# A change to a kernel

A Trainium2 kernel in raw Bass. Each change is traced through the code before it is run; then its result is given, and at the end why.

## The inputs

The reference program's inputs, by name, type and shape:

~~~text
x: float32 [8, 256, 256]
ctx_512: float32 [8, 1601, 64]
L0_xattn_Wq: float32 [2048, 256]
L0_xattn_w_kc_q: float32 [16, 128, 192]
L0_xattn_w_kc_kv: float32 [16, 128, 64]
L0_xattn_W_qr: float32 [16, 192, 64]
L0_xattn_W_kr: float32 [16, 64, 64]
L0_xattn_Wo: float32 [256, 2048]
L0_ffn_W_r: float32 [256, 1]
L0_ffn_b_r: float32 [1]
L0_ffn_W1: float32 [256, 1024]
L0_ffn_b1: float32 [1024]
L0_ffn_W2: float32 [1024, 256]
L0_ffn_b2: float32 [256]
L0_ffn_position_ids: int32 [4, 512]
L0_ffn_cache_position: int32 [512]
L1_xattn_Wq: float32 [256, 256]
L1_xattn_Wkv_expand: float32 [512, 64]
L1_xattn_Wout: float32 [256, 256]
L1_ffn_Wg: float32 [256, 8]
L1_ffn_W1: float32 [8, 256, 352]
L1_ffn_W3: float32 [8, 256, 352]
L1_ffn_W2: float32 [8, 352, 256]
L1_ffn_sw1: float32 [256, 352]
L1_ffn_sw3: float32 [256, 352]
L1_ffn_sw2: float32 [352, 256]
~~~

## The kernel

This version passes the check below. Parts that the changes do not touch are left out, as marked.

~~~python
from contextlib import ExitStack
import numpy as np
import concourse.bass as bass
from concourse import mybir
ALU = mybir.AluOpType
ACT = mybir.ActivationFunctionType
F32 = mybir.dt.float32
F16 = mybir.dt.float16
BF16 = mybir.dt.bfloat16
U32 = mybir.dt.uint32
AX = mybir.AxisListType
P = 128
BF_NP = mybir.dt.np(BF16)
B, S, D = 8, 256, 256
L = 1601
ST = S // P
NT = B * ST
# ... lines 18 to 21 left out
HALF = DCQ // 2
# ... lines 23 to 25 left out
REM = HALF - (P - HALF)
# ... lines 27 to 29 left out
SHIFT_ROWS = 16
# ... lines 31 to 52 left out
    link(nc.vector.scalar_tensor_tensor(out=tmp, in0=var, scalar=EPS, in1=tmp, op0=ALU.add, op1=ALU.mult))
    link(nc.vector.tensor_scalar(tmp, tmp, -0.5, 1.5, ALU.mult, ALU.add))
    link(nc.vector.tensor_tensor(rstd, rstd, tmp, ALU.mult))
def phase_weights(nc, ctx, t, keep):
    def sb(name, shape, dt=F32):
        return ctx.enter_context(nc.sbuf_tensor(name, shape, dt))
    def sem(name):
        return new_semaphore(nc, name)
# ... lines 61 to 71 left out
    w2 = sb("a_w2", [P, H0, DK * DCQ])
# ... lines 73 to 95 left out
    ident = sb("a_ident", [P, P])
# ... lines 97 to 106 left out
    m_scaled, stored = sem("m_scaled"), sem("a_stored")
# ... lines 108 to 119 left out
    with nc.Block() as block:
# ... lines 121 to 294 left out
        def _(dve):
            count = [0]
            def link(ins):
                count[0] += 1
                ins.then_inc(chain, 1)
                dve.wait_ge(chain, count[0])
# ... lines 301 to 320 left out
            def pieces(h, part):
                g, rows = h // 2, w2[:, h, :].rearrange("p (a k) -> p a k", k=HALF)
# ... lines 323 to 380 left out
    def sb(name, shape, dt=F32):
        return ctx.enter_context(nc.sbuf_tensor(name, shape, dt))
    def sem(name):
        return new_semaphore(nc, name)
# ... lines 385 to 419 left out
            def link(ins):
                count[0] += 1
                ins.then_inc(chain, 1)
                dve.wait_ge(chain, count[0])
# ... lines 424 to 467 left out
def phase_attention0(nc, ctx, t, keep):
    def sb(name, shape, dt=F32):
        return ctx.enter_context(nc.sbuf_tensor(name, shape, dt))
    def sem(name):
        return new_semaphore(nc, name)
# ... lines 473 to 498 left out
    psS = [ctx.enter_context(nc.psum_tensor(f"c_psS{i}", [P, 1024], F32)) for i in range(2)]
# ... lines 500 to 514 left out
    sent = [sem(f"sent{i}") for i in range(2)]
    zeroed = sem("c_zeroed")
# ... lines 517 to 529 left out
    def refill_scores(queue, b, g):
        c0, c1 = GROUPS[g][0] * P, min(GROUPS[g][1] * P, L)
        for part, whole in ((kk1, KK1), (kk2, KK2)):
            queue.dma_start(part[:, c0:c1], whole[:, bass.ds(b * L + c0, c1 - c0)]).then_inc(in_kk[g], 16)
# ... lines 534 to 537 left out
    with nc.Block() as block:
        @block.sync
        def _(sp):
# ... lines 541 to 555 left out
            sp.sem_inc(sent[0], 16)
            sp.sem_inc(sent[1], 16)
            def step(n, p, u, last=None, x=None):
# ... lines 559 to 598 left out
                sp.dma_start(t["acc_scr"][n], acc[u % 2][:]).then_inc(sent[u % 2], 16)
# ... lines 600 to 614 left out
            for u in range(2):
                sp.wait_ge(sent[u], 16 + 16 * (H0 // 2))
# ... lines 617 to 620 left out
            for u in range(2):
                sp.wait_ge(sent[u], 16 + 16 * (N // 2))
# ... lines 623 to 632 left out
        def _(pe):
# ... lines 634 to 708 left out
            pe.sem_inc(pv_done, 4)
# ... lines 710 to 772 left out
        def _(act):
            def q_high(p, slot):
                act.wait_ge(qk_full, p + 1)
                for u in range(2):
                    rows = slice(u * DC, (u + 1) * DC)
                    nc.scalar.activation(q1[slot + u][rows, :], psQ[rows, S:2 * S], ACT.Copy).then_inc(qh_done, 1)
            def q_other(p, slot):
                act.wait_ge(qh_done, 4 * p + 2)
                for u in range(2):
                    rows, other = slice(u * DC, (u + 1) * DC), slice((1 - u) * DC, (2 - u) * DC)
                    nc.scalar.activation(q1[slot + u][other, :], q1[slot + u][rows, :], ACT.Copy).then_inc(qh_done, 1)
            def shift_copy(n, slot):
                act.wait_ge(shift_full, n + 1)
                for st in range(ST):
                    last = nc.scalar.activation(q2[slot][0:2 * SHIFT_ROWS, st * P:(st + 1) * P],
                                                shiftT[st * 2 * SHIFT_ROWS:(st + 1) * 2 * SHIFT_ROWS, :], ACT.Copy)
                last.then_inc(shift_done, 1)
            def exp(n, g, slot):
# ... lines 791 to 796 left out
                nc.scalar.activation(prob[g][0:r, 0:w], psS[g % 2][0:r, 0:w], ACT.Exp, bias=keep["ln1024"][0:r, :],
                                     scale=exp_scale[slot][0:r, :]).then_inc(exp_done, 1)
# ... lines 799 to 802 left out
            act.sem_inc(exp_done, 2)
            act.sem_inc(pv_drained, 1)
# ... lines 805 to 810 left out
            with act.Fori(0, N // AHEAD) as j:
                for u in range(AHEAD):
# ... lines 813 to 823 left out
                    act.wait_ge(sent[u % 2], 16 * (2 * j + u // 2) + 16)
                    nc.scalar.activation(acc[u % 2][:].rearrange("p s w -> p (s w)"), psV[:, 0:ST * W],
                                         ACT.Copy).then_inc(pv_drained, 1)
        @block.vector
        def _(dve):
# ... lines 829 to 838 left out
            def add_first(p):
                dve.wait_ge(turnA, 3 * p + 3)
                nc.vector.tensor_tensor(roped[:, 0:2, :].rearrange("p e s -> p (e s)"), psQ[:],
                                        ropeB[:, 0:2, :].rearrange("p e s -> p (e s)"), ALU.add).then_inc(ropedA, 1)
            def turn_second(p):
                dve.wait_ge(qR_full, p + 1)
                for e in range(2):
                    rows, other = slice(e * REM, (e + 1) * REM), slice((1 - e) * REM, (2 - e) * REM)
# ... lines 847 to 851 left out
            def add_second(p):
                dve.wait_ge(turnR, 3 * p + 3)
                nc.vector.tensor_tensor(roped[:, 2, :], psQ[:, 0:S], ropeB[:, 2, :], ALU.add).then_inc(ropedR, 1)
            def q_low(p, slot):
                dve.wait_ge(qh_done, 4 * p + 2)
                for u in range(2):
                    rows = slice(u * DC, (u + 1) * DC)
# ... lines 859 to 884 left out
            for slot in range(AHEAD):
                nc.vector.memset(q2[slot][2 * SHIFT_ROWS:DC, :], 0.0).then_inc(zeroed, 1)
            dve.wait_ge(zeroed, AHEAD)
# ... lines 888 to 953 left out
def phase_project0(nc, ctx, t, keep, x):
    def sb(name, shape, dt=F32):
        return ctx.enter_context(nc.sbuf_tensor(name, shape, dt))
    def sem(name):
        return new_semaphore(nc, name)
# ... lines 959 to 961 left out
    ident = sb("d_ident", [P, P])
# ... lines 963 to 968 left out
    in_c = sem("d_in_c")
# ... lines 970 to 973 left out
    with nc.Block() as block:
# ... lines 975 to 987 left out
        def _(dve):
            def combine(b, u, j):
# ... lines 990 to 992 left out
                nc.vector.tensor_tensor(cs[u][:].rearrange("p s h d -> p h s d"), acc[u][:, :, :, 0:DC],
                                        acc[u][:, :, :, DC:2 * DC], ALU.add).then_inc(chain, 1)
                dve.wait_ge(chain, 4 * b + 2)
                dve.sem_inc(cs_read, 1)
# ... lines 997 to 1004 left out
                dve.sem_inc(cs_ready, 1)
            def add_rows(b):
                for s in range(ST):
                    dve.wait_ge(o_full, 2 * b + s + 3)
                    xt = x[:, bass.ds(2 * b + s, 1), :].rearrange("p o d -> p (o d)")
                    nc.vector.tensor_tensor(xt, xt, psO[s][:, 0:D], ALU.add).then_inc(o_done, 1)
            dve.sem_inc(cs_read, 2)
            dve.sem_inc(o_done, 2)
# ... lines 1013 to 1023 left out
        def _(pe):
            pe.wait_ge(in_c, 16)
            pe.wait_ge(keep["in_wvo"], 16)
            pe.sem_inc(t_full, 8)
            pe.sem_inc(o_full, 2)
# ... lines 1029 to 1048 left out
        def _(act):
            act.dma_start(ident[:], t["ident"]).then_inc(in_c, 16)
            act.dma_start(x[:], t["x"].rearrange("b (s p) d -> p (b s) d", p=P)).then_inc(in_x, 16)
            act.sem_inc(t_done, 4)
            with act.Fori(0, B // 2) as j:
                for u in range(2):
                    b = 2 * j + u
                    for s in range(ST):
                        for half in range(2):
# ... lines 1058 to 1060 left out
                            nc.scalar.activation(
                                cT[s][:, 4 * half:4 * half + 4, :].rearrange("p g c -> p (g c)"),
                                psT[2 * s + half][:], ACT.Copy).then_inc(t_done, 1)
class Norm:
    POOL_TILES = 3
    def __init__(self, nc, ctx, t, x, xn, xT, tag, banks):
        def sb(name, shape, dt=F32):
            return ctx.enter_context(nc.sbuf_tensor(tag + name, shape, dt))
        def sem(name):
            return new_semaphore(nc, tag + name)
        self.nc, self.t, self.x, self.xn, self.xT, self.banks = nc, t, x, xn, xT, banks
        self.ident = sb("n_ident", [P, P])
# ... lines 1073 to 1086 left out
    def sync(self, sp):
        sp.dma_start(self.ident[:], self.t["ident"]).then_inc(self.in_ident, 16)
# ... lines 1089 to 1091 left out
    def vector(self, dve):
        nc = self.nc
        count = [0]
        def link(ins):
            count[0] += 1
            ins.then_inc(self.chain, 1)
            dve.wait_ge(self.chain, count[0])
        link(nc.vector.memset(self.eps[:], EPS))
        layer_norm_stats(dve, nc, self.agg_done, self.x, self.stats, self.agg, NT)
        dve.sem_inc(self.var_ready, 1)
        dve.wait_ge(self.root_ready, 1)
        rstd_refined(nc, link, self.rstd[:], self.root[:], self.agg, self.tmp[:])
        dve.sem_inc(self.rstd_ready, 1)
# ... lines 1105 to 1130 left out
    def scalar_columns(self, act):
        nc = self.nc
        for g in range(NT // 2):
            act.wait_ge(self.full, g + 1)
            nc.scalar.activation(self.xT[:, :, 256 * g:256 * (g + 1)],
                                 self.banks[g % len(self.banks)][:].rearrange("p (c s) -> p c s", c=DK),
                                 ACT.Copy).then_inc(self.done, 1)
CAP = 64
DFF = 1024
FT = DFF // P
# ... lines 1141 to 1143 left out
OUT_OF_RANGE = 16384.0
def phase_ffn0(nc, ctx, t, x, xn, xT):
    def sb(name, shape, dt=F32):
        return ctx.enter_context(nc.sbuf_tensor("e_" + name, shape, dt))
    def sem(name):
        return new_semaphore(nc, "e_" + name)
# ... lines 1150 to 1159 left out
    w2 = sb("w2", [P, FT, D])
    rows = sb("rows", [P, NT * P])
# ... lines 1162 to 1166 left out
    slot = sb("slot", [P, NT])
    base = sb("base", [P, NT])
    gate = sb("gate", [P, NT])
# ... lines 1170 to 1176 left out
    in_c, in_w = sem("in_c"), sem("in_w")
# ... lines 1178 to 1181 left out
    h_full, h_done, y_full, y_done = sem("h_full"), sem("h_done"), sem("y_full"), sem("y_done")
# ... lines 1183 to 1185 left out
    with nc.Block() as block:
        @block.sync
        def _(sp):
            norm.sync(sp)
            sp.dma_start(upper[:], t["upper"]).then_inc(in_c, 16)
            sp.dma_start(iota[:], t["iota"]).then_inc(in_c, 16)
            sp.dma_start(base[:], t["cap_base"]).then_inc(in_c, 16)
            sp.dma_start(wr[:], t["L0_ffn_W_r"].rearrange("(c d) o -> d (c o)", d=P),
                         allow_slow_non_contiguous=True).then_inc(in_c, 16)
            sp.dma_start(br[:], t["L0_ffn_b_r"].partition_broadcast(P)).then_inc(in_c, 16)
            sp.dma_start(b1[:], t["L0_ffn_b1"].rearrange("(f p) -> p f", p=P),
                         allow_slow_non_contiguous=True).then_inc(in_w, 16)
            sp.dma_start(b2[:], t["L0_ffn_b2"].partition_broadcast(P)).then_inc(in_w, 16)
            sp.dma_start(w1[:], t["L0_ffn_W1"].rearrange("(c d) f -> d c f", d=P)).then_inc(in_w, 16)
            sp.dma_start(w2[:], t["L0_ffn_W2"].rearrange("(f p) d -> p f d", p=P)).then_inc(in_w, 16)
# ... lines 1201 to 1204 left out
        def _(dve):
            norm.vector(dve)
            count = [0]
            def link(ins):
                count[0] += 1
                ins.then_inc(chain, 1)
                dve.wait_ge(chain, count[0])
            link(nc.vector.memset(onesf[:], 1.0))
            link(nc.vector.memset(onesb[:], 1.0))
            dve.wait_ge(in_c, 80)
# ... lines 1215 to 1217 left out
            for k in range(NB):
                dve.wait_ge(r_full, k + 1)
                nc.vector.tensor_scalar(rows[:, k * 512:(k + 1) * 512], ps[k][:], br[:, 0:1], None,
                                        ALU.add).then_inc(r_done, 1)
# ... lines 1222 to 1251 left out
            for k in range(SEL_T + 1):
                if k < SEL_T:
                    dve.wait_ge(y_full, k + 1)
                    nc.vector.tensor_tensor(y[:, k, :], ps[k][:, 0:D], b2[:], ALU.add).then_inc(y_done, 1)
                for j in range(max(k - 1, 0) * TPS, k * TPS):
                    dve.wait_ge(b_full, j + 1)
                    nc.vector.scalar_tensor_tensor(out=x[:, j, :], in0=ps[4 + j % 4][:, 0:D],
                                                   scalar=gate[:, j:j + 1], in1=x[:, j, :],
                                                   op0=ALU.mult, op1=ALU.add).then_inc(b_done, 1)
        @block.tensor
        def _(pe):
            def put_back(j):
                pe.wait_ge(y_done, j // TPS + 1)
# ... lines 1265 to 1276 left out
            pe.wait_ge(in_c, 80)
# ... lines 1278 to 1301 left out
            pe.wait_ge(in_w, 64)
# ... lines 1303 to 1313 left out
            for k in range(SEL_T):
# ... lines 1315 to 1317 left out
                mm.then_inc(y_full, 1)
# ... lines 1319 to 1323 left out
        def _(act):
            norm.scalar_root(act)
            norm.scalar_columns(act)
            for g in range(NT // 4):
                act.wait_ge(pt_full, g + 1)
                nc.scalar.activation(pickT[:, 4 * g:4 * g + 4, :].rearrange("p j c -> p (j c)"), ps[4 + g][:],
                                     ACT.Copy).then_inc(pt_done, 1)
            act.wait_ge(in_w, 64)
# ... lines 1332 to 1341 left out
def phase_qkv1(nc, ctx, t, x, xn, xT, qT, kT, v, vm):
    def sb(name, shape, dt=F32):
        return ctx.enter_context(nc.sbuf_tensor("f_" + name, shape, dt))
    def sem(name):
        return new_semaphore(nc, "f_" + name)
# ... lines 1347 to 1355 left out
    in_c, in_wq = sem("in_c"), sem("in_wq")
# ... lines 1357 to 1360 left out
    with nc.Block() as block:
        @block.sync
        def _(sp):
            norm.sync(sp)
            sp.dma_start(wkv[:], t["L1_xattn_Wkv_expand"].rearrange("(c e) d -> e c d", e=P)).then_inc(in_c, 16)
            for b in range(B):
                sp.dma_start(c[:, b * ST:(b + 1) * ST, :],
                             t["ctx_512"][b, 0:S, :].rearrange("(s p) d -> p s d", p=P)).then_inc(in_c, 16)
# ... lines 1369 to 1376 left out
        def _(pe):
            pe.wait_ge(norm.in_ident, 16)
            pe.wait_ge(in_c, 16 * (1 + B))
# ... lines 1380 to 1423 left out
        def _(act):
            norm.scalar_root(act)
            act.wait_ge(a_full, 1)
            nc.scalar.activation(wkvT[:], psA[0][0:DC, :], ACT.Copy).then_inc(a_done, 1)
            for g in range(NQ):
                act.wait_ge(a_full, 2 + g)
                nc.scalar.activation(cT[:, g * 512:(g + 1) * 512], psA[(1 + g) % 3][0:DC, :],
                                     ACT.Copy).then_inc(a_done, 1)
            act.wait_ge(a_full, 2 + NQ)
            nc.scalar.activation(wqT[:].rearrange("p c e -> p (c e)"), psA[(1 + NQ) % 3][:],
                                 ACT.Copy).then_inc(a_done, 1)
            for e in range(DK):
                for g in range(NQ):
                    n = 2 + NQ + e * NQ + g
                    act.wait_ge(a_full, n + 1)
                    nc.scalar.activation(kT[:, e, g * 512:(g + 1) * 512], psA[n % 3][:],
                                         ACT.Copy).then_inc(a_done, 1)
# ... lines 1441 to 1454 left out
def phase_attention1(nc, ctx, t, x, qT, kT, v, vm):
    def sb(name, shape, dt=F32):
        return ctx.enter_context(nc.sbuf_tensor("g_" + name, shape, dt))
    def sem(name):
        return new_semaphore(nc, "g_" + name)
    ident = sb("ident", [P, P])
# ... lines 1461 to 1475 left out
    psS = [ctx.enter_context(nc.psum_tensor(f"g_psS{i}", [P, 1024], F32)) for i in range(2)]
# ... lines 1477 to 1479 left out
    in_c, wo_full, wo_done = sem("in_c"), sem("wo_full"), sem("wo_done")
# ... lines 1481 to 1505 left out
    with nc.Block() as block:
        @block.sync
        def _(sp):
            sp.dma_start(ident[:], t["ident"]).then_inc(in_c, 16)
            sp.dma_start(identb[:], t["identb"]).then_inc(in_c, 16)
            sp.dma_start(causal[:], t["causal"]).then_inc(in_c, 16)
            sp.dma_start(hmask[:], t["hmask"]).then_inc(in_c, 16)
            sp.dma_start(wo[:], t["L1_xattn_Wout"].rearrange("(c e) d -> e c d", e=P)).then_inc(in_c, 16)
            def queries(b, u):
                sp.dma_start(q[u][:], qT[:, :, bass.ds(b * S, S)]).then_inc(in_q[u], 16)
# ... lines 1516 to 1524 left out
        def _(pool):
# ... lines 1526 to 1536 left out
            pool.wait_ge(in_c, 80)
# ... lines 1538 to 1547 left out
        def _(pe):
            def scores(b, k, u):
                js, w, st = unit(k)
                hh = k // 3
                slot = psS[k % 2]
# ... lines 1553 to 1555 left out
                j0, step = js[0], js[1] - js[0]
                for i in range(2):
                    rows = slice(i * 64, (i + 1) * 64)
# ... lines 1559 to 1614 left out
            pe.wait_ge(in_c, 80)
# ... lines 1616 to 1620 left out
            pe.sem_inc(t_full, 1)
            pe.sem_inc(pv_done, 2)
# ... lines 1623 to 1647 left out
        def _(act):
# ... lines 1649 to 1660 left out
            def drain_t(b, k):
# ... lines 1662 to 1664 left out
                nc.scalar.activation(pT[k % 2][:, 1024 - ACT_COLS:], psT[:, 1024 - ACT_COLS:],
                                     ACT.Copy).then_inc(pt_act, 1)
            def copy_r(b, hh):
# ... lines 1668 to 1670 left out
                nc.scalar.activation(rT[:], psX[:, 0:S], ACT.Copy).then_inc(r_copied, 1)
            act.sem_inc(exp_done, 1)
            act.sem_inc(r_copied, 1)
# ... lines 1674 to 1688 left out
        def _(dve):
# ... lines 1690 to 1703 left out
            def reciprocals(b, hh):
# ... lines 1705 to 1708 left out
                nc.vector.tensor_copy(recx[:].rearrange("p s h w -> p (s h) w"),
                                      rec[:].unsqueeze(2).broadcast_to([P, ST * NH, HD])).then_inc(r_ready, 1)
# ... lines 1711 to 1715 left out
            def add(b):
                dve.wait_ge(p_full, b + 1)
                rows = x[:, bass.ds(b * ST, ST), :]
                nc.vector.tensor_tensor(rows, rows, psX[:].rearrange("p (s d) -> p s d", s=ST),
                                        ALU.add).then_inc(p_done, 1)
            dve.wait_ge(wo_full, 1)
            nc.vector.tensor_copy(woT[:].rearrange("p c e -> p (c e)"), psX[:]).then_inc(wo_done, 1)
            dve.sem_inc(pt_done, 1)
            dve.sem_inc(o_done, 1)
            dve.sem_inc(p_done, 1)
# ... lines 1726 to 1743 left out
            with dve.Fori(0, B // 2 - 1) as j:
                batch(2 * j + 1, 1)
                batch(2 * j + 2, 0)
            batch(B - 1, 1)
            normalise(B - 1, 1)
# ... lines 1749 to 1762 stand in the diff
    rank = sb("rank", [P, E1])
    ebase = sb("ebase", [P, E1])
    sw1 = sb("sw1", [P, DK, HID])
    sw3 = sb("sw3", [P, DK, HID])
    sw2 = sb("sw2", [P, FTN, D])
    w1 = [sb(f"w1_{i}", [P, DK, HID]) for i in range(2)]
# ... lines 1769 to 1779 stand in the diff
    tot = sb("tot", [P, NT])
    val = sb("val", [P, NT, E1])
    oh = sb("oh", [P, NT, E1])
    ohb = sb("ohb", [P, NT, E1], BF16)
    cum = sb("cum", [P, NT, E1])
# ... lines 1785 to 1813 stand in the diff
        sp.dma_start(d1[:], a1.rearrange("(c d) f -> d c f", d=P)).then_inc(s, 16)
        sp.dma_start(d3[:], a3.rearrange("(c d) f -> d c f", d=P)).then_inc(s, 16)
        sp.dma_start(d2[:, 0:2, :], a2[0:256, :].rearrange("(c f) d -> f c d", f=P)).then_inc(s, 16)
        sp.dma_start(d2[0:96, 2, :], a2[256:352, :]).then_inc(s, 16)
    with nc.Block() as block:
        @block.sync
        def _(sp):
            norm.sync(sp)
            sp.dma_start(ident[:], t["ident"]).then_inc(in_c, 16)
# ... lines 1823 to 1885 stand in the diff
                for f in ((0,), (1, 2))[part]:
                    f0, fw = FT1[f]
                    slot = psH[f]
                    pe.wait_ge(g_done, FTN * n + f + 1)
                    for k, a in enumerate((a1, a3)):
                        for c in range(DK):
                            mm = pe.matmul(slot[0:fw, k * CAP1:(k + 1) * CAP1], a[:, c, f0:f0 + fw],
                                           moving(c), start=(c == 0), stop=(c == DK - 1))
                    mm.then_inc(h_full, 1)
            def down(n, a2, u):
                for r in range(2):
                    if r == 0:
                        pe.wait_ge(g_done, FTN * n + 6)
                    pe.wait_ge(y_done, 2 * n + r + 1)
                    for f, (_, fw) in enumerate(FT1):
                        mm = pe.matmul(psY[r][:, 0:D], g[u][0:fw, f, r * P:(r + 1) * P], a2[0:fw, f, :],
                                       start=(f == 0), stop=(f == FTN - 1))
# ... lines 1903 to 1909 stand in the diff
                                   start=(c == 0), stop=(c == DK - 1))
            mm.then_inc(l_full, 1)
            pe.wait_ge(in_s, 64)
            def shared(n, i, last):
                moving = (lambda c: xT[:, c, i * CAP1:(i + 1) * CAP1] if isinstance(i, int) else
                          xT[:, c, bass.ds(i * CAP1, CAP1)])
                hidden(n, sw1, sw3, moving, 0)
                if last is not None:
# ... lines 1918 to 1929 stand in the diff
                pe.wait_ge(xt_done, e + 2)
                hidden(HEAD + e, w1[u], w3[u], lambda c: xt[u][:, c, :], 0)
                hidden(HEAD + e, w1[u], w3[u], lambda c: xt[u][:, c, :], 1)
# ... lines 1933 to 1943 left out
            mm.then_inc(cum_full, 1)
            with pe.Fori(1, HEAD // 2) as j:
                for u in range(2):
# ... lines 1947 to 1956 stand in the diff
                last = (n, sw2, n % 2)
            down(*last)
        @block.scalar
        def _(act):
            def silu(n, u, fs=(0, 1, 2)):
                for f in fs:
                    fw = FT1[f][1]
                    act.wait_ge(h_full, FTN * n + f + 1)
# ... lines 1965 to 1982 stand in the diff
            act.wait_ge(l_done, 2)
            nc.scalar.activation(ex[:], ex[:], ACT.Exp).then_inc(ex_ready, 1)
            with act.Fori(0, HEAD // 2) as j:
# ... lines 1986 to 2001 stand in the diff
            def link(ins):
                count[0] += 1
                ins.then_inc(chain, 1)
                dve.wait_ge(chain, count[0])
            def gated(n, u, fs=(0, 1, 2)):
                for f in fs:
                    fw = FT1[f][1]
                    dve.wait_ge(silu_done, FTN * n + f + 1)
                    nc.vector.tensor_tensor(g[u][0:fw, f, :], act_s[u][0:fw, f, :],
                                            psH[f][0:fw, CAP1:2 * CAP1], ALU.mult).then_inc(g_done, 1)
            def add_shared(n, i):
                for r in range(2):
# ... lines 2014 to 2024 stand in the diff
            link(nc.vector.tensor_reduce(top[:], logit[:], AX.X, ALU.max))
            nc.vector.tensor_tensor(ex[:], logit[:], top[:].unsqueeze(2).broadcast_to([P, NT, E1]),
                                    ALU.subtract).then_inc(l_done, 1)
            dve.wait_ge(ex_ready, 1)
            link(nc.vector.tensor_reduce(tot[:], ex[:], AX.X, ALU.add))
            link(nc.vector.tensor_reduce(top[:], ex[:], AX.X, ALU.max))
            link(nc.vector.tensor_tensor(val[:], ex[:], top[:].unsqueeze(2).broadcast_to([P, NT, E1]), ALU.is_ge))
            link(nc.vector.tensor_tensor(val[:], val[:], rank[:].unsqueeze(1).broadcast_to([P, NT, E1]), ALU.mult))
            link(nc.vector.tensor_reduce(pos[:], val[:], AX.X, ALU.max))
            link(nc.vector.tensor_tensor(oh[:], val[:], pos[:].unsqueeze(2).broadcast_to([P, NT, E1]),
# ... lines 2035 to 2041 stand in the diff
            gated(1, 1, (0,))
            add_shared(0, 0)
            gated(1, 1, (1, 2))
            dve.wait_ge(cum_full, 1)
            link(nc.vector.tensor_tensor(cum[:].rearrange("p t e -> p (t e)"), psR[:, 0:NT * E1],
                                         oh[:].rearrange("p t e -> p (t e)"), ALU.mult))
            link(nc.vector.tensor_reduce(pos[:], cum[:], AX.X, ALU.add))
            link(nc.vector.tensor_scalar(keepm[:], pos[:], CAP1 + 0.5, None, ALU.is_lt))
# ... lines 2050 to 2057 stand in the diff
            with dve.Fori(1, HEAD // 2) as j:
                for u in range(2):
                    n = 2 * j + u
                    gated(n, u, (0,))
# ... lines 2062 to 2092 stand in the diff
        e = np.arange(0, dim, 2, dtype=np.float32) / np.float32(dim)
        inv = (np.float32(1.0) / np.power(10000.0, e.astype(np.float64)).astype(np.float32)).astype(np.float32)
        f = (np.arange(length, dtype=np.float32)[:, None] * inv[None, :]).astype(np.float64)
        return (np.repeat(np.sin(f), 2, axis=1).astype(np.float32),
                np.repeat(np.cos(f), 2, axis=1).astype(np.float32))
    sin_q, cos_q = rope(S, DCQ)
    sin_k, cos_k = rope(L, DC)
    sq, cq = sin_q.T, cos_q.T
    def paired(low, high):
        own, k = np.arange(P) % HALF, P - HALF
        return np.concatenate([low[own], high[own], np.concatenate([low[k:], high[k:]])], axis=1)
    tabs = {
# ... lines 2105 to 2107 left out
    sgn = np.concatenate([-sin_k[:, :DC // 2], sin_k[:, DC // 2:]], axis=1)
    for name, tab in (("cosk", cos_k), ("sink", sgn)):
        full = np.zeros((LT * P, DC), np.float32)
        full[:L] = tab
        tabs[name] = full.reshape(LT, P, DC).transpose(1, 0, 2)
    tabs["ident"] = np.eye(P, dtype=np.float32)
    tabs["upper"] = np.triu(np.ones((P, P), np.float32)).astype(BF_NP)
    tabs["iota"] = np.broadcast_to(np.arange(P, dtype=np.float32), (P, P))
    first = np.repeat(np.arange(B, dtype=np.float32) % 2 * CAP - 1.0, ST)
    tabs["cap_base"] = np.broadcast_to(first, (P, NT))
    tabs["identb"] = np.eye(P, dtype=np.float32).astype(BF_NP)
# ... lines 2119 to 2124 stand in the diff
def build(nc, t):
    LIVE.clear()
    with ExitStack() as whole:
        def sb(ctx, name, shape, dt=F32):
            return ctx.enter_context(nc.sbuf_tensor(name, shape, dt))
        k_unscale = sb(whole, "k_unscale", [P, 1])
        kv = sb(whole, "kv", [P, B * LT * DC])[:]
# ... lines 2132 to 2134 left out
        layer0 = whole.enter_context(ExitStack())
# ... lines 2136 to 2161 left out
        with ExitStack() as ctx:
            phase_context(nc, ctx, t, keep)
        with ExitStack() as ctx:
# ... lines 2165 to 2171 stand in the diff
        with ExitStack() as ctx:
            phase_ffn0(nc, ctx, t, x, xn, xT)
        clear_semaphores(nc)
        with ExitStack() as layer1:
# ... lines 2176 to 2178 left out
            vm = [sb(layer1, f"vm{i}", [P, ST * HH, NH * VROW]) for i in range(2)]
            with ExitStack() as ctx:
                phase_qkv1(nc, ctx, t, x, xn, xT, qT, kT, v, vm)
# ... lines 2182 to 2188 stand in the diff
        "L1_ffn_W2", "L1_ffn_sw1", "L1_ffn_sw3", "L1_ffn_sw2"]
def kernel(**inputs):
    import numpy as _np
# ... lines 2192 to 2206 left out
~~~

## The check

Each version is built for the chip and then run in the instruction-level simulator with its race detector on. The run must end, and the outputs must be finite and agree with the reference within bounds. A version can fail by a data race, a semaphore race, a deadlock, NaN or inf, wrong values, a read of memory that it has not written, or a refusal by the build. The simulator fills memory that was never written with NaN and refuses most reads of bytes that still belong to an earlier tile.

## Change 1, to the kernel above

~~~diff
--- before.py
+++ after.py
@@ -1749,14 +1749,18 @@
             add(B - 1)
 E1, HID = 8, 352
 CAP1 = B * S // E1
+RW = D + 2
 FT1 = [(0, 128), (128, 128), (256, 96)]
-def phase_moe(nc, ctx, t, x, xn, xT):
+def phase_moe(nc, ctx, t, x, rows, xT):
     def sb(name, shape, dt=F32):
         return ctx.enter_context(nc.sbuf_tensor("m_" + name, shape, dt))
     def sem(name):
         return new_semaphore(nc, "m_" + name)
     FTN = len(FT1)
+    xn = rows[:, :, 0:D]
+    row_ids, row_gates = rows[:].bitcast(U32)[:, :, D:D + 1], rows[:, :, D + 1:D + 2]
     ident = sb("ident", [P, P])
+    token = sb("token", [P, NT], U32)
     upper = sb("upper", [P, P], BF16)
     onesb = sb("ones", [P, P], BF16)
     wg = sb("wg", [P, DK, E1])
@@ -1769,11 +1773,12 @@
     w3 = [sb(f"w3_{i}", [P, DK, HID]) for i in range(2)]
     w2 = [sb(f"w2_{i}", [P, FTN, D]) for i in range(2)]
     xt = [sb(f"xt{i}", [P, DK, CAP1]) for i in range(2)]
-    xd = [sb(f"xd{i}", [P, 2, D]) for i in range(2)]
+    xd = sb("xd", [P, E1, 2, RW])
     act_s = [sb(f"s{i}", [P, FTN, CAP1]) for i in range(2)]
     g = [sb(f"g{i}", [P, FTN, CAP1]) for i in range(2)]
     yo = [sb(f"yo{i}", [P, 2, D]) for i in range(2)]
-    zero = sb("zero", [P, NT * D // 4])
+    empty = sb("empty", [P, NT // 4, RW])
+    zero = sb("zero", [P, NT // 4 * D])
     logit = sb("logit", [P, NT, E1])
     top = sb("top", [P, NT])
     ex = sb("ex", [P, NT, E1])
@@ -1785,29 +1790,29 @@
     pos = sb("pos", [P, NT])
     ebs = sb("ebs", [P, NT])
     keepm = sb("keepm", [P, NT])
-    gate = sb("gate", [P, NT])
     slot = sb("slot", [P, NT])
     s_idx = sb("s_idx", [P, NT], U32)
-    g_idx = sb("g_idx", [P, NT], U32)
     back = sb("back", [P, NT, D])
     psR = ctx.enter_context(nc.psum_tensor("m_psR", [P, 512], F32))
     psH = [ctx.enter_context(nc.psum_tensor(f"m_psH{i}", [P, 512], F32)) for i in range(4)]
     psY = [ctx.enter_context(nc.psum_tensor(f"m_psY{i}", [P, 512], F32)) for i in range(2)]
     in_c, in_s, in_z = sem("in_c"), sem("in_s"), sem("in_z")
     in_w = [sem(f"in_w{i}") for i in range(2)]
-    in_xd = [sem(f"in_xd{i}") for i in range(2)]
+    in_xd = [sem(f"in_xd{e}") for e in range(E1)]
+    in_back = [sem(f"in_back{k}") for k in range(4)]
+    emptied, named, gates_ready = sem("emptied"), sem("named"), sem("gates_ready")
     zeroed, chain, const = sem("zeroed"), sem("chain"), sem("const")
     l_full, l_done, ex_ready = sem("l_full"), sem("l_done"), sem("ex_ready")
     oh_ready, cum_full, idx_ready = sem("oh_ready"), sem("cum_full"), sem("idx_ready")
-    scattered, gathered = sem("scattered"), sem("gathered")
+    scattered = sem("scattered")
     xt_full, xt_done = sem("xt_full"), sem("xt_done")
     h_full, silu_done, g_done = sem("h_full"), sem("silu_done"), sem("g_done")
     y_full, y_done = sem("y_full"), sem("y_done")
-    stored = [sem(f"stored{i}") for i in range(2)]
+    sent = [sem(f"m_sent{i}") for i in range(2)]
     out_sent = sem("out_sent")
     x_final = sem("x_final")
     NS = B * S // CAP1
-    HEAD = NS // 2
+    HEAD = 3 * NS // 4
     TAILS = [(HEAD + E1 + i, HEAD + i) for i in range(NS - HEAD)]
     norm = Norm(nc, ctx, t, x, xn, xT, "m_", psH)
     def load_ffn(sp, s, d1, d3, d2, a1, a3, a2):
@@ -1823,63 +1828,71 @@
             sp.dma_start(upper[:], t["upper"]).then_inc(in_c, 16)
             sp.dma_start(rank[:], t["rank"]).then_inc(in_c, 16)
             sp.dma_start(ebase[:], t["ebase"]).then_inc(in_c, 16)
+            sp.dma_start(token[:], t["token"]).then_inc(in_c, 16)
             sp.dma_start(wg[:], t["L1_ffn_Wg"].rearrange("(c d) e -> d c e", d=P)).then_inc(in_c, 16)
             load_ffn(sp, in_s, sw1, sw3, sw2, t["L1_ffn_sw1"], t["L1_ffn_sw3"], t["L1_ffn_sw2"])
-            sp.wait_ge(zeroed, 1)
+            sp.wait_ge(emptied, 2)
             for k in range(4):
                 sp.dma_start(t["xd_scr"].rearrange("(k p r) d -> k p (r d)", k=4, p=P)[k],
-                             zero[:]).then_inc(in_z, 16)
+                             empty[:].rearrange("p r d -> p (r d)")).then_inc(in_z, 16)
             def weights(e, u):
                 ap = [a[bass.ds(e, 1)].rearrange("o a b -> (o a) b")
                       for a in (t["L1_ffn_W1"], t["L1_ffn_W3"], t["L1_ffn_W2"])]
                 load_ffn(sp, in_w[u], w1[u], w3[u], w2[u], *ap)
-            for u in range(2):
-                sp.sem_inc(stored[u], 16)
             weights(0, 0)
             weights(1, 1)
+            sp.wait_ge(zeroed, 1)
+            for k in range(4):
+                sp.dma_start(t["routed_scr"].rearrange("(k p r) d -> k p (r d)", k=4, p=P)[k],
+                             zero[:]).then_inc(in_z, 16)
             sp.wait_ge(scattered, 16 * NT)
-            for u in range(2):
-                sp.dma_start(xd[u][:], t["xd_scr"][u * CAP1:(u + 1) * CAP1, :].rearrange("(c p) d -> p c d", p=P)
-                             ).then_inc(in_xd[u], 16)
-            with sp.Fori(0, E1 // 2) as j:
+            for e in range(E1):
+                sp.dma_start(xd[:, e], t["xd_scr"][e * CAP1:(e + 1) * CAP1, :].rearrange("(c p) d -> p c d", p=P)
+                             ).then_inc(in_xd[e], 16)
+            with sp.Fori(0, E1 // 2 - 1) as j:
                 for u in range(2):
                     e = 2 * j + u
                     sp.wait_ge(y_full, 2 * (HEAD + e) + 2)
-                    weights((e + 2) % E1, u)
-                    sp.dma_start(xd[u][:], t["xd_scr"][bass.ds(((e + 2) % E1) * CAP1, CAP1), :]
-                                 .rearrange("(c p) d -> p c d", p=P)).then_inc(in_xd[u], 16)
-                    sp.wait_ge(y_done, 2 * (HEAD + e) + 4)
-                    sp.dma_start(t["oe_scr"][bass.ds(e * CAP1, CAP1), :].rearrange("(c p) d -> p c d", p=P),
-                                 yo[u][:]).then_inc(stored[u], 16)
+                    weights(e + 2, u)
             for u in range(2):
-                sp.wait_ge(in_w[u], 64 * (E1 // 2 + 1))
-                sp.wait_ge(in_xd[u], 16 * (E1 // 2 + 1))
-                sp.wait_ge(stored[u], 16 + 16 * (E1 // 2))
-            for j in range(NT // 4):
-                sp.wait_ge(x_final, 4 * j + 4)
-                sp.dma_start(t["out"].rearrange("b (s p) d -> p (b s) d", p=P)[:, 4 * j:4 * j + 4, :],
-                             x[:, 4 * j:4 * j + 4, :]).then_inc(out_sent, 16)
-            sp.wait_ge(out_sent, 16 * (NT // 4))
+                sp.wait_ge(sent[u], 32 * (E1 // 2) + 32)
+            for k in range(4):
+                rows_k = slice(k * NT // 4, (k + 1) * NT // 4)
+                sp.dma_start(back[:, rows_k, :],
+                             t["routed_scr"].rearrange("(j p) d -> p j d", p=P)[:, rows_k, :]).then_inc(in_back[k], 16)
+            for k in range(4):
+                rows_k = slice(k * NT // 4, (k + 1) * NT // 4)
+                sp.wait_ge(x_final, k + 1)
+                sp.dma_start(t["out"].rearrange("b (s p) d -> p (b s) d", p=P)[:, rows_k, :],
+                             x[:, rows_k, :]).then_inc(out_sent, 16)
+            for u in range(2):
+                sp.wait_ge(in_w[u], 64 * (E1 // 2))
+            sp.wait_ge(out_sent, 64)
         @block.gpsimd
         def _(pool):
+            nc.gpsimd.memset(empty[:], 0.0).then_inc(emptied, 1)
             nc.gpsimd.memset(zero[:], 0.0).then_inc(zeroed, 1)
+            pool.wait_ge(emptied, 1)
+            nc.gpsimd.memset(empty[:].bitcast(U32)[:, :, D:D + 1], int(OUT_OF_RANGE)).then_inc(emptied, 1)
             norm.gpsimd(pool)
-            pool.wait_ge(in_z, 64)
+            pool.wait_ge(in_z, 128)
+            pool.wait_ge(named, 1)
+            pool.wait_ge(gates_ready, 1)
             pool.wait_ge(idx_ready, 1)
             norm.wait_rows(pool)
             for j in range(NT):
                 nc.gpsimd.indirect_dma_start(
                     out=t["xd_scr"], out_offset=bass.IndirectOffsetOnAxis(ap=s_idx[:, j:j + 1], axis=0),
-                    in_=xn[:, j, :], in_offset=None, bounds_check=E1 * CAP1 - 1, oob_is_err=False
+                    in_=rows[:, j, :], in_offset=None, bounds_check=E1 * CAP1 - 1, oob_is_err=False
                 ).then_inc(scattered, 16)
-            for u in range(2):
-                pool.wait_ge(stored[u], 16 + 16 * (E1 // 2))
-            for j in range(NT):
-                nc.gpsimd.indirect_dma_start(
-                    out=back[:, j, :], out_offset=None, in_=t["oe_scr"],
-                    in_offset=bass.IndirectOffsetOnAxis(ap=g_idx[:, j:j + 1], axis=0),
-                    bounds_check=E1 * CAP1 - 1, oob_is_err=False).then_inc(gathered, 16)
-            pool.wait_ge(gathered, 16 * NT)
+            for e in range(E1):
+                for r in range(2):
+                    pool.wait_ge(y_done, 2 * (HEAD + e) + r + 3)
+                    nc.gpsimd.indirect_dma_start(
+                        out=t["routed_scr"],
+                        out_offset=bass.IndirectOffsetOnAxis(ap=xd[:].bitcast(U32)[:, e, r, D:D + 1], axis=0),
+                        in_=yo[e % 2][:, r, :], in_offset=None, bounds_check=B * S - 1, oob_is_err=False
+                    ).then_inc(sent[e % 2], 16)
         @block.tensor
         def _(pe):
             def hidden(n, a1, a3, moving, part):
@@ -1903,7 +1916,7 @@
                     mm.then_inc(y_full, 1)
             norm.tensor(pe)
             norm.wait_columns(pe)
-            pe.wait_ge(in_c, 80)
+            pe.wait_ge(in_c, 96)
             for j in range(NT):
                 for c in range(DK):
                     mm = pe.matmul(psR[:, j * E1:(j + 1) * E1], xT[:, c, j * P:(j + 1) * P], wg[:, c, :],
@@ -1918,12 +1931,12 @@
                     down(*last)
                 hidden(n, sw1, sw3, moving, 1)
             def own(e, j, u, last):
-                pe.wait_ge(in_xd[u], 16 * j + 16)
+                pe.wait_ge(in_xd[e], 16)
                 pe.wait_ge(xt_done, e + 1)
                 for c in range(DK):
                     for r in range(2):
                         mm = pe.transpose(psH[3][:, c * 256 + r * P:c * 256 + (r + 1) * P],
-                                          xd[u][:, r, c * P:(c + 1) * P], ident[:])
+                                          xd[:, e, r, c * P:(c + 1) * P], ident[:])
                 mm.then_inc(xt_full, 1)
                 down(*last)
                 pe.wait_ge(in_w[u], 64 * j + 64)
@@ -1947,10 +1960,8 @@
                     n = 2 * j + u
                     shared(n, n, (n - 1, sw2, 1 - u))
             own(0, 0, 0, (HEAD - 1, sw2, 1))
-            with pe.Fori(0, E1 // 2 - 1) as j:
-                own(2 * j + 1, j, 1, (HEAD + 2 * j, w2[0], 0))
-                own(2 * j + 2, j + 1, 0, (HEAD + 2 * j + 1, w2[1], 1))
-            own(E1 - 1, E1 // 2 - 1, 1, (HEAD + E1 - 2, w2[0], 0))
+            for e in range(1, E1):
+                own(e, e // 2, e % 2, (HEAD + e - 1, w2[(e - 1) % 2], (e - 1) % 2))
             last = (HEAD + E1 - 1, w2[1], 1)
             for n, i in TAILS:
                 shared(n, i, last)
@@ -1965,18 +1976,10 @@
                     act.wait_ge(g_done, FTN * n + f + 1)
                     nc.scalar.activation(act_s[u][0:fw, f, :], psH[f][0:fw, 0:CAP1], ACT.Silu
                                          ).then_inc(silu_done, 1)
-            def copy_out(e, j, u):
-                for r in range(2):
-                    if r == 0:
-                        act.wait_ge(stored[u], 16 * j + 16)
-                    act.wait_ge(y_full, 2 * (HEAD + e) + r + 1)
-                    nc.scalar.activation(yo[u][:, r, :], psY[r][:, 0:D], ACT.Copy).then_inc(y_done, 1)
-            def own(e, u, last=None):
+            def own(e, u):
                 act.wait_ge(xt_full, e + 1)
                 nc.scalar.activation(xt[u][:].rearrange("p c s -> p (c s)"), psH[3][:],
                                      ACT.Copy).then_inc(xt_done, 1)
-                if last is not None:
-                    copy_out(*last)
                 silu(HEAD + e, u)
             norm.scalar_root(act)
             norm.scalar_columns(act)
@@ -1986,16 +1989,11 @@
                 for u in range(2):
                     silu(2 * j + u, u)
             act.sem_inc(xt_done, 1)
-            own(0, 0)
-            with act.Fori(0, E1 // 2 - 1) as j:
-                own(2 * j + 1, 1, (2 * j, j, 0))
-                own(2 * j + 2, 0, (2 * j + 1, j, 1))
-            own(E1 - 1, 1, (E1 - 2, E1 // 2 - 1, 0))
-            for k, (n, _) in enumerate(TAILS):
-                silu(n, n % 2, (0,))
-                if k == 0:
-                    copy_out(E1 - 1, E1 // 2 - 1, 1)
-                silu(n, n % 2, (1, 2))
+            with act.Fori(0, E1 // 2) as j:
+                for u in range(2):
+                    own(2 * j + u, u)
+            for n, _ in TAILS:
+                silu(n, n % 2)
         @block.vector
         def _(dve):
             count = [0]
@@ -2014,11 +2012,19 @@
                     dve.wait_ge(y_full, 2 * n + r + 1)
                     row = x[:, bass.ds(2 * i + r, 1), :].rearrange("p o d -> p (o d)")
                     nc.vector.tensor_tensor(row, row, psY[r][:, 0:D], ALU.add).then_inc(y_done, 1)
+            def weigh(e):
+                for r in range(2):
+                    if r == 0 and e >= 2:
+                        dve.wait_ge(sent[e % 2], 32 * (e // 2))
+                    dve.wait_ge(y_full, 2 * (HEAD + e) + r + 1)
+                    nc.vector.tensor_scalar(yo[e % 2][:, r, :], psY[r][:, 0:D], xd[:, e, r, D + 1:D + 2], None,
+                                            ALU.mult).then_inc(y_done, 1)
             norm.vector(dve)
             nc.vector.memset(onesb[:], 1.0).then_inc(const, 1)
             dve.sem_inc(g_done, FTN)
             dve.sem_inc(y_done, 2)
-            dve.wait_ge(in_c, 80)
+            dve.wait_ge(in_c, 96)
+            nc.vector.tensor_copy(row_ids, token[:].unsqueeze(2)).then_inc(named, 1)
             dve.wait_ge(l_full, 1)
             nc.vector.tensor_copy(logit[:].rearrange("p t e -> p (t e)"), psR[:, 0:NT * E1]).then_inc(l_done, 1)
             dve.wait_ge(l_done, 1)
@@ -2035,7 +2041,8 @@
                                          ALU.is_equal))
             nc.vector.tensor_copy(ohb[:], oh[:]).then_inc(oh_ready, 1)
             link(nc.vector.reciprocal(tot[:], tot[:]))
-            link(nc.vector.tensor_tensor(gate[:], tot[:], top[:], ALU.mult))
+            nc.vector.tensor_tensor(row_gates, tot[:].unsqueeze(2), top[:].unsqueeze(2),
+                                    ALU.mult).then_inc(gates_ready, 1)
             link(nc.vector.tensor_tensor(val[:], oh[:], ebase[:].unsqueeze(1).broadcast_to([P, NT, E1]), ALU.mult))
             link(nc.vector.tensor_reduce(ebs[:], val[:], AX.X, ALU.add))
             gated(0, 0)
@@ -2050,8 +2057,6 @@
             link(nc.vector.scalar_tensor_tensor(out=slot[:], in0=pos[:], scalar=-1.0, in1=ebs[:],
                                                 op0=ALU.add, op1=ALU.add))
             link(nc.vector.tensor_tensor(slot[:], slot[:], keepm[:], ALU.mult))
-            link(nc.vector.tensor_copy(g_idx[:], slot[:]))
-            link(nc.vector.tensor_tensor(gate[:], gate[:], keepm[:], ALU.mult))
             link(nc.vector.tensor_scalar(keepm[:], keepm[:], -OUT_OF_RANGE, OUT_OF_RANGE, ALU.mult, ALU.add))
             link(nc.vector.tensor_tensor(slot[:], slot[:], keepm[:], ALU.add))
             nc.vector.tensor_copy(s_idx[:], slot[:]).then_inc(idx_ready, 1)
@@ -2062,31 +2067,33 @@
                     add_shared(n - 1, n - 1)
                     gated(n, u, (1, 2))
             add_shared(HEAD - 1, HEAD - 1)
-            with dve.Fori(0, E1 // 2) as j:
-                for u in range(2):
-                    gated(HEAD + 2 * j + u, u)
-            def add_own(j0, j1):
-                for j in range(j0, j1):
-                    nc.vector.scalar_tensor_tensor(out=x[:, j, :], in0=back[:, j, :], scalar=gate[:, j:j + 1],
-                                                   in1=x[:, j, :], op0=ALU.mult, op1=ALU.add).then_inc(x_final, 1)
+            for e in range(E1):
+                if e > 0:
+                    weigh(e - 1)
+                gated(HEAD + e, e % 2)
             for k, (n, i) in enumerate(TAILS):
                 gated(n, n % 2, (0,))
-                if k > 0:
+                if k == 0:
+                    weigh(E1 - 1)
+                else:
                     add_shared(n - 1, i - 1)
                 gated(n, n % 2, (1, 2))
-            dve.wait_ge(gathered, 16 * NT)
             dve.wait_ge(y_done, 2 * n + 2)
-            add_own(0, NT - 4)
-            add_shared(n, i)
-            dve.wait_ge(y_done, 2 * n + 4)
-            add_own(NT - 4, NT)
+            for k in range(4):
+                rows_k = slice(k * NT // 4, (k + 1) * NT // 4)
+                if k == 3:
+                    add_shared(n, i)
+                    dve.wait_ge(y_done, 2 * n + 4)
+                dve.wait_ge(in_back[k], 16)
+                nc.vector.tensor_tensor(x[:, rows_k, :], x[:, rows_k, :], back[:, rows_k, :],
+                                        ALU.add).then_inc(x_final, 1)
 SCRATCH = {
     "w2_scr": (NP0, P, DK * PQ),
     "m_scr": (NP0, P, PQ),
     "wvo_scr": (P, H0 // 2, D),
     "acc_scr": (B * H0, P, ST, 2 * DC + 1),
-    "xd_scr": (E1 * CAP1, D),
-    "oe_scr": (E1 * CAP1, D),
+    "xd_scr": (E1 * CAP1, RW),
+    "routed_scr": (B * S, D),
 }
 def tables():
     def rope(length, dim):
@@ -2119,6 +2126,7 @@
     tabs["causal"] = np.where(np.tril(np.ones((P, P), bool)), 0.0, MASKED).astype(np.float32).astype(BF_NP)
     tabs["hmask"] = np.tile(np.repeat(np.eye(NH // 2, dtype=np.float32), HD, axis=0), (2, 1))
     tabs["rank"] = np.broadcast_to(np.arange(E1, 0, -1, dtype=np.float32), (P, E1))
+    tabs["token"] = np.arange(B * S, dtype=np.uint32).reshape(NT, P).T
     tabs["ebase"] = np.broadcast_to(np.arange(E1, dtype=np.float32) * CAP1, (P, E1))
     tabs["ident16"] = np.eye(P, dtype=np.float16)
     return {k: np.ascontiguousarray(v) for k, v in tabs.items()}
@@ -2165,7 +2173,8 @@
             phase_attention0(nc, ctx, t, keep)
         layer0.close()
         x = sb(whole, "x_rows", [P, NT, D])
-        xn = sb(whole, "xn_rows", [P, NT, D])
+        rows = sb(whole, "xn_rows", [P, NT, RW])
+        xn = rows[:, :, 0:D]
         xT = sb(whole, "xT_rows", [P, DK, B * S])
         with ExitStack() as ctx:
             phase_project0(nc, ctx, t, keep, x)
@@ -2182,7 +2191,7 @@
             with ExitStack() as ctx:
                 phase_attention1(nc, ctx, t, x, qT, kT, v, vm)
         with ExitStack() as ctx:
-            phase_moe(nc, ctx, t, x, xn, xT)
+            phase_moe(nc, ctx, t, x, rows, xT)
 _INS = ["x", "ctx_512", "L0_xattn_Wq", "L0_xattn_w_kc_q", "L0_xattn_w_kc_kv", "L0_xattn_W_qr", "L0_xattn_W_kr",
         "L0_xattn_Wo", "L0_ffn_W_r", "L0_ffn_b_r", "L0_ffn_W1", "L0_ffn_b1", "L0_ffn_W2", "L0_ffn_b2",
         "L1_xattn_Wq", "L1_xattn_Wkv_expand", "L1_xattn_Wout", "L1_ffn_Wg", "L1_ffn_W1", "L1_ffn_W3",
~~~

### Trace

1. Hunks in order.
- `RW = D + 2 = 258`. `phase_moe` takes `rows`, and `xn` becomes its columns 0..255. `row_ids` is column 256 as U32 and `row_gates` is column 257. `token` is new.
- `xd` becomes one [P, 8, 2, 258] tensor. `empty` [P, 4, 258] is new, and `gate` and `g_idx` go.
- Semaphores: `in_xd` has eight, `in_back` four, and `emptied`, `named`, `gates_ready` and `sent[2]` are new. `stored` and `gathered` go. `HEAD` goes from 4 to 6.
- SP: the `token` load, fills of `xd_scr` and `routed_scr`, eight `xd` loads, a shorter weight loop, waits on `sent`, `back` loads, and output.
- Pool: memsets, row scatter, and one scatter per (e, r) into `routed_scr`.
- PE: `in_c` 96, and `own` unrolled over e.
- ACT: `copy_out` goes.
- DVE: `weigh` is added, ids and gates go into `rows`, and the final add comes in four parts.
- Scratch shapes, the `token` table and the allocation of `rows` change.

2. Constants. NT=16, E1=8, CAP1=256, NS=8, HEAD=6, and TAILS is [(14,6),(15,7)]. Tasks 0..5 are shared, 6..13 are experts and 14..15 are shared. HEAD is even, so task HEAD+e has the parity of e, and `g[u]`, `act_s[u]` and `w2[u]` agree on PE, ACT and DVE. PE runs `Fori(1, 3)`, giving n=2..5, ACT runs `Fori(0, 3)` and DVE `Fori(1, 3)`. These match.

3. Are `in_c` waits right? The increments are ident, upper, rank, ebase, token and wg: 6*16=96. PE and DVE wait for 96, so `token` has landed before `tensor_copy(row_ids, ...)`.

4. Could `empty` be sent half written? The first memset raises `emptied` to 1, Pool waits for 1, the id column memset raises it to 2, and SP waits for 2. The wait between them also meets the Trainium skill's GPSIMD page, which says consecutive Pool instructions do not order the cores. Each fill moves 4*258 elements per partition on both sides.

5. Who writes all 258 columns before the row scatter? Columns 0..255 come from the norm, with `norm.wait_rows(pool)` kept. Column 256 is covered by `named`, column 257 by `gates_ready`. `in_z >= 128` covers four fills of `xd_scr` and four of `routed_scr`. SP issues all eight before `wait_ge(scattered, 256)`, so no cycle forms there. The gate's inputs are `tot`, linked after the reciprocal, and `top`, linked at its reduction. The chain count is kept locally, so removed links leave it consistent.

6. Do dropped tokens stay right? `slot` becomes 0 and then 16384, beyond the bound 2047, so no row is written and `routed_scr` keeps its zero. Unused slots hold id 16384 and are skipped by the second scatter. Token ids are unique, so no destination repeats, except ids that are out of range.

7. Does anyone read `xd` before it lands? PE waits `in_xd[e] >= 16` in `own`. `weigh(e)` waits for `y_full`, which PE raises after that wait. Pool waits for `y_done`, which follows `weigh`. All three readers are ordered. `weigh` reads one tensor from PSUM and a [P, 1] SBUF scalar and writes fp32 SBUF, which VectorE may do.

8. `y_done` by hand. It starts at 2, and task n row r takes it to 2n+r+3. Pool's wait for e=0, r=0 is 12+3=15, and `weigh(0)` row 0 is the 13th increment after 2, making 15. For e=7, r=1 the wait is 26+4=30, and task 13 row 1 gives 30. `down(n)` waits 2n+r+1, the previous task's row. DVE runs `weigh(e-1)` before `gated(HEAD+e)`, while PE runs `down` of e-1 before `hidden` of e, so neither waits on a later act of the other.

9. Weights. SP loops e=0..5 and loads experts 2..7 after `y_full >= 2(6+e)+2`, when PE has finished reading. `in_w[u]` totals 4*64=256. PE's last wait is 64*3+64=256, and SP's final wait is 256. This agrees.

10. Is `yo` reuse closed? For `weigh(2)` the wait is `sent[0] >= 32`, and expert 0 supplies two scatters of 16, which is 32. `weigh(3)` needs `sent[1] >= 32` from expert 1. `weigh(6)` needs 96, from experts 0, 2 and 4. These counts are without any starting credit and are exact.

11. What does SP wait for at the end? The line is `sp.wait_ge(sent[u], 32 * (E1 // 2) + 32)`, that is 160. Increments of `sent[u]` are only `.then_inc(sent[e % 2], 16)` in Pool's loop. For u=0, e=0, 2, 4, 6 with r=0, 1 gives 8*16=128. For u=1, e=1, 3, 5, 7 also gives 128.

12. Might a credit of 32 exist elsewhere? The old `sp.sem_inc(stored[u], 16)` is deleted and nothing replaces it for `sent`. The one span of `phase_moe` left out is a few PE lines that the change does not touch. `sent` is a new local there, so old lines cannot raise it. The `sent` of `phase_attention0` is a separate object with its own credit. A credit of 32 would also make the waits in step 10 too weak. The value 160 is never reached.

13. What follows from that wait? SP never issues the `back` loads, so `in_back[k]` stays 0. DVE stops at `dve.wait_ge(in_back[0], 16)`, `x_final` stays 0 and no output is stored. Pool, PE and ACT finish their streams. The stall does not depend on timing.

14. Remaining places. `xn` as a strided view has uses in left-out norm lines, which cannot be judged. `xd` adds 12,416 bytes and `empty` 4,128. The tensors visible in this phase, with kv, x, rows and xT, come to roughly 170 KiB, well under the 208 KiB the Trainium skill's SBUF page gives. The DVE tail waits `y_done` 32, then 34 after `add_shared(15, 7)`. Both counts are reached.

15. Forecast. The only fault found is certain on every schedule: SP waits for 160 on semaphores that end at 128. No race or wrong access was found ahead of it, so the run is expected to stop with SP and DVE waiting.

Verdict before the run: it deadlocks (chance of passing: 2 in 100).

### Result

The version deadlocked.

~~~text
DeadlockException: Deadlock detected!
simulate(): machine quiescent with 10 timeline(s) still parked — deadlock:
  The program has branches, so an instruction said to be still to come may never run.
  Core 0: SP is stuck at I-6134 (EventSemaphore, just before kernel.py:1861): m_m_sent0 (Sem175) is 128 and must be >= 160. Everything found on this core that adds to it has run; PL I-6269 (DMACopy, kernel.py:1891) is the last in program order.
  Core 0: ACT is stuck at I-7331 (EventSemaphore, just after kernel.py:1977): barrier_Pool_Activation_PE_DVE_SP_release (Sem97) is 0 and must be >= 1. PL I-7340 (EventSemaphore) would add 4, but comes 1 instruction after I-7339, where PL is stuck.
  Core 0: PE is stuck at I-7333 (EventSemaphore, just after kernel.py:1914): barrier_Pool_Activation_PE_DVE_SP_release (Sem97) is 0 and must be >= 1. PL I-7340 (EventSemaphore) would add 4, but comes 1 instruction after I-7339, where PL is stuck.
  Core 0: PL is stuck at I-7339 (EventSemaphore, just after kernel.py:1891): barrier_Pool_Activation_PE_DVE_SP_gather (Sem96) is 2 and must be >= 4. SP I-7336 (Drain, just af
~~~

## Trying a fix

Steps 11 to 13 found this fault. SP's line reports `m_m_sent0` at 128 with 160 asked, after every increment found on the core has run. The ACT, PE and Pool lines are barrier waits behind SP; the cut-off message ends before any DVE line.

~~~diff
--- before.py
+++ after.py
@@ -1856,5 +1856,5 @@
                     weights(e + 2, u)
             for u in range(2):
-                sp.wait_ge(sent[u], 32 * (E1 // 2) + 32)
+                sp.wait_ge(sent[u], 32 * (E1 // 2))
             for k in range(4):
                 rows_k = slice(k * NT // 4, (k + 1) * NT // 4)
~~~

Each `sent[u]` ends at 128, which is now the count asked for, so SP waits for all sixteen scatters into `routed_scr` and then loads `back`. DVE can then raise `x_final` four times. No space or other count changes. The risk is in what the stall hid: the four-part final add, the output stores and the comparison of values, together with left-out norm lines. The printed counts there agree. Chance of passing: 89 in 100.

The patched version passed the check.

The pass confirms that 128 on each `sent` lets SP go on to the `back` loads, and that nothing the stall hid fails in the simulator; the patched version was not run on a chip. The patch cures the fault: SP still waits for all eight scatters of each parity before it reads `routed_scr`. It takes back no part of the change.

## Why change 1 failed

The deciding rule follows from the code, and the runs bear it out: a wait for at least a count must not ask for more than the semaphore's starting value plus the increments that can run before the wait passes. Before the change, `sp.sem_inc(stored[u], 16)` supplied the extra that the final wait on `stored` asked for. A chip running the same program would hang too, since nothing there could add the missing 32 (not run).

The trace in hindsight. The forecast was right. Step 11 decided it, and step 12 excluded a hidden credit. Step 14 has one false statement about this version: "Both counts are reached." `y_done` reaches 32 after task 14, but `add_shared(15, 7)` runs only at k=3, and DVE stops at `in_back[0]` with k=0, so 34 is never reached. Step 13 had already placed that stop. Its "finish their streams" holds for the bodies of Pool, PE and ACT; the message parks them at the barrier after. The norm accesses in step 14 rested on left-out lines. The patched version keeps the strided `xn`, the counts of steps 8 to 10 and the space use, so its pass settles those doubts for the simulator.

To carry over. For each wait on a semaphore, the final wait outside the loops included, add up the increments that can run before it passes, any starting credit among them, and compare the sum with the count asked. Do this again whenever a semaphore is replaced or a credit is deleted.
